# A change to a kernel

A Trainium2 kernel in raw Bass. Each change is traced through the code before it is run; then its result is given, and at the end why.

## The inputs

From the reference program:

~~~python
kernel_name = 'mk_audio_tower_d1_tok_audfeat1024_r4_a0508b'
~~~

The reference program's inputs, by name, type and shape:

~~~text
x: float32 [64, 125, 256]
L0_tok_Wd: float32 [512, 512]
L0_tok_bd: float32 [512]
L0_tok_Wp: float32 [256, 512]
L0_tok_bp: float32 [256]
L0_tok_gamma: float32 [256]
L0_tok_beta: float32 [256]
L0_attn_Wq: float32 [256, 256]
L0_attn_Wk: float32 [256, 256]
L0_attn_Wv: float32 [256, 256]
L0_attn_Wo: float32 [256, 256]
L0_attn_W_down_kv: float32 [256, 64]
L0_attn_W_up_k: float32 [64, 256]
L0_attn_W_up_v: float32 [64, 256]
L0_ffn_W1: float32 [4, 256, 1024]
L0_ffn_b1: float32 [4, 1024]
L0_ffn_W2: float32 [4, 1024, 256]
L0_ffn_b2: float32 [4, 256]
L0_ffn_Wu: float32 [256, 1]
L0_ffn_bu: float32 [1]
~~~

## The kernel

This version passes the check below. Parts that the changes do not touch are left out, as marked.

~~~python
from contextlib import ExitStack
import concourse.bass as bass
from concourse import mybir
F32 = mybir.dt.float32
F32R = mybir.dt.float32r
ALU = mybir.AluOpType
ACT = mybir.ActivationFunctionType
AX = mybir.AxisListType
P = 128
CLIPS, FRAMES, D = 64, 125, 256
S = FRAMES // 2
HALF = 64
TILES = CLIPS // 2
ROWS = 2 * S
F2D = 2 * D
HEADS, DH, LAT = 16, 16, 64
QUADS, HPQ = 4, 4
FF, EXPERTS = 1024, 4
KD, KF, KT = D // P, F2D // P, FF // P
CHUNKS, TPC = 8, TILES // 8
CW = TPC * ROWS
LN_EPS = 1e-5
CLAMP = 10000.0
SCALE_INV = 16.0
LAST_LAG = 4
PEELED = 3
WCOLS = KD * FF
PREP = 2 * WCOLS // CHUNKS
def build(nc, x, Wd, bd, Wp, bp, gamma, beta, Wq, Wk, Wv, Wo, Wdown, Wupk, Wupv,
          W1, b1, W2, b2, Wu, bu, c_ident, c_decay, c_headmask, c_gate, out):
    ctx = ExitStack()
    with ctx:
        def sem(name):
            return ctx.enter_context(nc.semaphore(name))
        def sb(name, shape, dt=F32, stack=None):
            return (stack or ctx).enter_context(nc.sbuf_tensor(name, shape, dt))
# ... lines 37 to 39 left out
        we_hi = [sb("we_hi0", [P, 2 * WCOLS], F32R)]
        we_lo = [sb("we_lo0", [P, 2 * WCOLS], F32R)]
        ident = sb("ident_sb", [P, P])
# ... lines 43 to 50 left out
        neg_bu = sb("neg_bu", [P, 1])
# ... lines 52 to 54 left out
        psum = ctx.enter_context(nc.psum_tensor("psum", [P, 8, 512], F32))
        scratch = resid[:, :, :].rearrange("p t d -> p (t d)")
        used = [0]
        def stage(cols):
            used[0] += cols
            return scratch[:, used[0] - cols:used[0]]
        wd_raw = stage(KF * F2D).rearrange("p (a b) -> p a b", a=KF)
        wp_raw = stage(KD * F2D).rearrange("p (a b) -> p a b", a=KD)
        wk_raw = stage(KD * D)
        wv_raw = stage(KD * D)
        wkv = stage(KD * D).rearrange("p (a b) -> p a b", a=KD)
        wkvT = stage(KD * D).rearrange("p (a b) -> p a b", a=KD)
        wdown = stage(KD * LAT).rearrange("p (a b) -> p a b", a=KD)
        b1_raw = stage(P)
        we_raw0 = stage(WCOLS)
        bias_raw = stage(F2D + D)
# ... lines 71 to 76 left out
        wq = sb("wq", [P, KD, D], stack=pa)
        wo = sb("wo", [P, KD, D], stack=pa)
        wkvd = sb("wkvd", [P, KD, LAT], stack=pa)
        wup = sb("wup", [LAT, 2 * D], stack=pa)
        bias2 = sb("bias2", [P, F2D + D], F32R, pa)
# ... lines 82 to 85 left out
        decay = sb("decay", [P, S], stack=pa)
# ... lines 87 to 91 left out
        ha_hi = sb("ha_hi", [P, 2 * TPC, HALF], F32R, pa)
        ha_lo = sb("ha_lo", [P, 2 * TPC, HALF], F32R, pa)
# ... lines 94 to 98 left out
        h0_stats = sb("h0_stats", [P, 6], stack=pa)
        h0_mv = sb("h0_mv", [P, 2], stack=pa)
# ... lines 101 to 111 left out
        k_exp = sb("k_exp", [P, QUADS, HPQ, S], stack=pa)
# ... lines 113 to 130 left out
        bk_f, bk_y, bk_s, bk_h, bk_x, bk_o = (0, 5, 6), 1, 3, 5, 6, 7
# ... lines 132 to 137 left out
        ps_sc_h = ps_sc.rearrange("p b (h k) -> p b h k", k=S)
# ... lines 139 to 145 left out
        ps_k = psum[:, bk_s + 1, 0:KD * P].rearrange("p (m c) -> p m c", m=KD)
        ps_pv = psum[:, bk_o, :].rearrange("p (h b e d) -> p h b e d", h=HEADS // 2, b=2, e=2)
        ps_e = psum[:, bk_y:bk_y + 2, :].rearrange("p b (j d) -> p (b j) d", j=2)
        ld_tok, ld_att, ld_small, ld_b1, ld_up = (sem(s) for s in ("ld_tok", "ld_att", "ld_small", "ld_b1", "ld_up"))
        ld_bias, ld_we0, ld_we = sem("ld_bias"), sem("ld_we0"), sem("ld_we")
        zeroed, wkv_sum, setup_pe, setup_hi, setup_lo = (sem(s) for s in ("zeroed", "wkv_sum", "setup_pe", "setup_hi", "setup_lo"))
        bias_h, bias_done, we0_hi, we0_lo = sem("bias_h"), sem("bias_done"), sem("we0_hi"), sem("we0_lo")
# ... lines 153 to 156 left out
        y_normed, y_scaled, h0_ok = sem("y_normed"), sem("y_scaled"), sem("h0_ok")
        h0_st_ok, h0_mv_ok, h0_ve_ok, h0_rstd_ok = sem("h0_st_ok"), sem("h0_mv_ok"), sem("h0_ve_ok"), sem("h0_rstd_ok")
# ... lines 159 to 161 left out
        sc_sum, sc_clipped, sc_decayed, max_ok, sc_shifted = (sem(s) for s in ("sc_sum", "sc_clipped", "sc_decayed", "max_ok", "sc_shifted"))
# ... lines 163 to 166 left out
        g_exp, g_step, w_ok = sem("g_exp"), sem("g_step"), sem("w_ok")
        f1_sum, h_ok, h_hi_ok, h_lo_ok, f2_sum = (sem(s) for s in ("f1_sum", "h_ok", "h_hi_ok", "h_lo_ok", "f2_sum"))
        h_pad, y_added, b2_added = sem("h_pad"), sem("y_added"), sem("b2_added")
        we_hi_ok, we_lo_ok, stored = sem("we_hi_ok"), sem("we_lo_ok"), sem("stored")
        N_SPLIT = KF + KF // 2
        N_SMALL = 9
        def runs(n, lag):
            return not isinstance(n, int) or 0 <= n - lag < TILES
        def wait(eng, s, n, more=0, each=1):
            if isinstance(n, int):
                count = min(n + more, TILES) * each
                if count > 0:
                    eng.wait_ge(s, count)
            else:
                eng.wait_ge(s, (n + more) * each)
        def tile_rows(t):
            return resid[:, bass.ds(t, 1), :].rearrange("p t d -> p (t d)")
        def clips_of(bank):
            return psum[:, bank, 0:CW].rearrange("p (b t) -> p b t", t=S)
        def steps(eng, step):
            for m in range(PEELED):
                for j in range(TPC):
                    step(m, j, TPC * m + j)
            with eng.Fori(PEELED, CHUNKS) as m:
                for j in range(TPC):
                    step(m, j, m * TPC + j)
            for j in range(LAST_LAG):
                step(CHUNKS, j, TILES + j)
        def ffn_in_window(m):
            return not isinstance(m, int) or m >= 2
        def older(m, age):
            return not isinstance(m, int) or m >= age
        def chunks(eng, chunk):
            chunk(0, CHUNKS - 1)
            for e in range(1, EXPERTS):
                chunk(e, 0)
                with eng.Fori(1, CHUNKS) as c:
                    chunk(e, c)
        block = ctx.enter_context(nc.Block())
        @block.sync
        def _(sp):
            for t in range(2):
                sp.dma_start(wd_raw[:, 2 * t:2 * t + 2, :], Wd.rearrange("(a p) f -> p a f", p=P)[:, 2 * t:2 * t + 2, :]).then_inc(ld_tok, 16)
            sp.dma_start(ident[:, :], c_ident).then_inc(ld_small, 16)
            sp.dma_start(wp_raw, Wp.rearrange("(a p) f -> p a f", p=P)).then_inc(ld_tok, 16)
            sp.wait_ge(zeroed, 1)
            def load_x(n):
                if not runs(n, 0):
                    return
                wait(sp, x_turned, n)
                for half in range(2):
                    rows = x[bass.ds(2 * n + half, 1), 0:2 * S, :].rearrange("a (t j) d -> (a t) (j d)", j=2)
                    for a, b in ((0, 48), (48, S)):
                        sp.dma_start(x_sb[HALF * half + a:HALF * half + b, :], rows[a:b, :]).then_inc(x_loaded, 16)
            load_x(0)
            for row in (0, 32):
                sp.dma_start(bias_raw[row:row + 1, 0:F2D], bd.rearrange("(a d) -> a d", a=1)).then_inc(ld_bias, 16)
                sp.dma_start(bias_raw[row:row + 1, F2D:], bp.rearrange("(a d) -> a d", a=1)).then_inc(ld_bias, 16)
            for src, dst in ((Wk, wk_raw), (Wv, wv_raw), (Wdown, wdown), (Wq, wq), (Wo, wo)):
                d = dst if len(dst.shape) == 3 else dst.rearrange("p (a b) -> p a b", a=KD)
                sp.dma_start(d[:, :, :], src.rearrange("(a p) f -> p a f", p=P)).then_inc(ld_att, 16)
            sp.dma_start(wup[:, 0:D], Wupk).then_inc(ld_up, 16)
            sp.dma_start(wup[:, D:], Wupv).then_inc(ld_up, 16)
            sp.dma_start(b1_raw[0:EXPERTS * KT, :], b1.rearrange("e (f p) -> (e f) p", p=P)).then_inc(ld_b1, 16)
            sp.dma_start(gamma_b[:, :], gamma.partition_broadcast(P)).then_inc(ld_small, 16)
            sp.dma_start(beta_b[:, :], beta.partition_broadcast(P)).then_inc(ld_small, 16)
            sp.dma_start(wu_b[:, :], Wu.rearrange("d o -> (d o)").partition_broadcast(P)).then_inc(ld_small, 16)
            sp.dma_start(neg_bu[:, :], bu.partition_broadcast(P)).then_inc(ld_small, 16)
            sp.dma_start(decay[:, :], c_decay).then_inc(ld_small, 16)
            sp.dma_start(headmask[:, :], c_headmask).then_inc(ld_small, 16)
            sp.dma_start(gate[:, :], c_gate).then_inc(ld_small, 16)
            sp.dma_start(b2_b[:, :, :].rearrange("p e d -> p (e d)"), b2.rearrange("e d -> (e d)").partition_broadcast(P)).then_inc(ld_small, 16)
            sp.dma_start(we_raw0.rearrange("p (k f) -> p k f", k=KD), W1[0].rearrange("(k p) f -> p k f", p=P)).then_inc(ld_we0, 16)
            def step(m, j, n):
                if isinstance(n, int) and n == 0:
                    return
                load_x(n)
                if isinstance(n, int) and n == 1:
                    sp.wait_ge(we0_lo, 1)
                    sp.dma_start(we_raw0.rearrange("p (k f) -> p k f", k=KT), W2[0].rearrange("(k p) f -> p k f", p=P)).then_inc(ld_we0, 16)
            steps(sp, step)
            sp.wait_ge(y_sum, TILES)
            for e in range(1, EXPERTS):
                if e > 1:
                    sp.wait_ge(we_lo_ok, CHUNKS * (e - 1))
                sp.dma_start(we_raw[:, 0:WCOLS].rearrange("p (k f) -> p k f", k=KD), W1[e].rearrange("(k p) f -> p k f", p=P)).then_inc(ld_we, 16)
                sp.dma_start(we_raw[:, WCOLS:].rearrange("p (k f) -> p k f", k=KT), W2[e].rearrange("(k p) f -> p k f", p=P)).then_inc(ld_we, 16)
            with sp.Fori(0, CHUNKS) as c:
                sp.wait_ge(y_added, c * TPC + TPC * ((EXPERTS - 1) * CHUNKS + 1))
                sp.wait_ge(b2_added, c * TPC + TPC * ((EXPERTS - 1) * CHUNKS + 1))
                for half in range(2):
                    for j in range(TPC):
                        o = out[bass.ds(2 * TPC * c + (2 * j + half), 1), :, :].rearrange("a t d -> (a t) d")
                        r = resid[:, bass.ds(TPC * c + j, 1), :].rearrange("p t d -> p (t d)")
                        for a, b in ((0, 48), (48, S)):
                            sp.dma_start(o[a:b, :], r[HALF * half + a:HALF * half + b, :]).then_inc(stored, 16)
            sp.wait_ge(stored, 16 * 4 * TILES)
        @block.gpsimd
        def _(pool):
            nc.gpsimd.memset(x_sb[:, :], 0.0).then_inc(zeroed, 1)
            nc.gpsimd.memset(bias2[:, :].bitcast(F32), 0.0).then_inc(zeroed, 1)
            nc.gpsimd.memset(ones[:, :].bitcast(F32), 1.0).then_inc(zeroed, 1)
            nc.gpsimd.memset(neg_half[:, :], -0.5).then_inc(zeroed, 1)
            nc.gpsimd.memset(eps[:, :], LN_EPS).then_inc(zeroed, 1)
            nc.gpsimd.memset(probs[:, :, :], 0.0).then_inc(zeroed, 1)
            nc.gpsimd.memset(q_bd[:, :, :], 0.0).then_inc(zeroed, 1)
            nc.gpsimd.memset(v_bd[:, :, :, :, :], 0.0).then_inc(zeroed, 1)
            for ha in (ha_hi, ha_lo):
                nc.gpsimd.memset(ha[:, :, S:].bitcast(F32), 0.0).then_inc(h_pad, 1)
            pool.wait_ge(ld_small, N_SMALL * 16)
            def rstd(n, mv, mv_ok, ve, ve_ok, r, r_ok):
                wait(pool, mv_ok, n, 1)
                nc.gpsimd.tensor_tensor(ve[:, :], mv[:, 1:2], eps[:, :], ALU.add).then_inc(ve_ok, 1)
                wait(pool, ve_ok, n, 1)
                nc.gpsimd.tensor_tensor(r[:, :], ve[:, :], neg_half[:, :], ALU.pow).then_inc(r_ok, 1)
            def pause():
                nc.gpsimd.tensor_tensor(tick[:, :], eps[:, :], eps[:, :], ALU.add)
            def step(m, j, n):
                if runs(n, 1):
                    h = tile_rows(n - 1)
                    wait(pool, y_normed, n - 1, 1)
                    pause()
                    nc.gpsimd.tensor_tensor(h, h, gamma_b[:, :], ALU.mult).then_inc(y_scaled, 1)
                    wait(pool, y_scaled, n - 1, 1)
                    pause()
                    nc.gpsimd.tensor_tensor(h, h, beta_b[:, :], ALU.add).then_inc(h0_ok, 1)
                if runs(n, 4):
                    rstd(n - 4, h1_mv, h1_mv_ok, h1_ve, h1_ve_ok, h1_rstd, h1_rstd_ok)
                if runs(n, 1):
                    rstd(n - 1, h0_mv, h0_mv_ok, h0_ve, h0_ve_ok, h0_rstd, h0_rstd_ok)
                if runs(n, 0):
                    rstd(n, y_mv, y_mv_ok, y_ve, y_ve_ok, y_rstd, y_rstd_ok)
                if runs(n, 1):
                    wait(pool, k_cp_ok, n - 1, 1)
                    wait(pool, sc_sum, n - 1)
                    nc.gpsimd.tensor_tensor(
                        k_exp[:, :, :, :],
                        k_cp[:, :, :].unsqueeze(2).broadcast_to([P, QUADS, HPQ, S]),
                        headmask[:, :].unsqueeze(1).unsqueeze(3).broadcast_to([P, QUADS, HPQ, S]),
                        ALU.mult).then_inc(k_exp_ok, 1)
                if isinstance(n, int) and n < 2:
                    part = slice(n * WCOLS, (n + 1) * WCOLS)
                    pool.wait_ge(we0_hi, n + 1)
                    nc.gpsimd.tensor_tensor(we_lo[0][:, part], we_raw0, we_hi[0][:, part].bitcast(F32),
                                            ALU.subtract).then_inc(we0_lo, 1)
            steps(pool, step)
            pool.wait_ge(at_sum, TILES)
            for h in (h_hi, h_lo):
                nc.gpsimd.memset(h[:, :, :, S:].bitcast(F32), 0.0).then_inc(h_pad, 1)
            for e in range(1, EXPERTS):
                with pool.Fori(0, CHUNKS) as c:
                    part = bass.ds(PREP * c, PREP)
                    pool.wait_ge(we_hi_ok, c + (CHUNKS * (e - 1) + 1))
                    nc.gpsimd.tensor_tensor(we_lo[e % 2][:, part], we_raw[:, part],
                                            we_hi[e % 2][:, part].bitcast(F32), ALU.subtract).then_inc(we_lo_ok, 1)
        @block.scalar
        def _(act):
            for k in range(N_SPLIT):
# ... lines 325 to 327 left out
                else:
                    dst = wpT_hi[:, 2 * (k - KF):2 * (k - KF) + 2, :].rearrange("p a d -> p (a d)")
                nc.scalar.activation(dst, psum[:, k, :], ACT.Copy).then_inc(setup_hi, 1)
            act.wait_ge(zeroed, 8)
            act.wait_ge(ld_bias, 64)
            nc.scalar.activation(bias2[0:1, :], bias_raw[0:1, :], ACT.Copy).then_inc(bias_h, 1)
            act.wait_ge(setup_pe, N_SPLIT + 1)
            nc.scalar.activation(wkvT[:, :, :].rearrange("p a b -> p (a b)"), psum[:, 6, :], ACT.Copy).then_inc(setup_hi, 1)
# ... lines 336 to 338 left out
            def hidden_relu(e, g, f, bank):
                act.wait_ge(f1_sum, g * KT + (f + 1))
                nc.scalar.activation(psum[:, bank, 0:CW], psum[:, bank, 0:CW], ACT.Relu,
                                     bias=b1T[:, e * KT + f:e * KT + f + 1]).then_inc(h_ok, 1)
            def hidden_hi(g, f, bank, hi, used):
                act.wait_ge(h_ok, g * KT + (f + 1))
                if not isinstance(used, int) or used > 0:
                    act.wait_ge(f2_sum, used)
                nc.scalar.activation(hi[:, :, 0:S], clips_of(bank), ACT.Copy).then_inc(h_hi_ok, 1)
            def gate_exp(c):
                act.wait_ge(logit_ok, c * TPC + TPC)
                nc.scalar.activation(u_exp[:, :], logit[:, :], ACT.Exp, bias=neg_bu[:, 0:1], scale=-1.0).then_inc(g_exp, 1)
            def step(m, j, n):
                if runs(n, 3):
# ... lines 353 to 358 left out
                if runs(n, 0):
                    wait(act, x_turned, n, 1)
                    wait(act, y_sum, n)
                    nc.scalar.activation(xT_hi[:, :, :], ps_xT, ACT.Copy).then_inc(xT_hi_ok, 1)
                if j == 0 and older(m, 2):
                    gate_exp(m - 2)
# ... lines 365 to 369 left out
                    wait(act, hid_turned, n)
                    nc.scalar.activation(hid[:, :], ps_h, ACT.Tanh).then_inc(hid_ok, 1)
                if ffn_in_window(m):
                    hidden_relu(0, m - 2, 2 * j + 1, bk_f[0])
                if runs(n, 4):
                    wait(act, xn2_turned, n - 4, 1)
                    nc.scalar.activation(
                        x2_hi[:, :, bass.ds(ROWS * (n - 4), ROWS)].rearrange("p k (b t) -> p k b t", b=2),
                        ps_x2T.rearrange("p (k b t) -> p k b t", k=KD, b=2)[:, :, :, 0:S], ACT.Copy).then_inc(x2_hi_ok, 1)
                if ffn_in_window(m):
                    hidden_hi(m - 2, 2 * j + 1, bk_f[0], ha_hi, (m - 2) * KT + (2 * j + 1))
                if runs(n, 2):
                    wait(act, sc_shifted, n - 2, 1)
                    nc.scalar.activation(probs[:, :, 0:S], probs[:, :, 0:S], ACT.Exp).then_inc(probs_ok, 1)
                if runs(n, 0):
                    wait(act, hid_turned, n, 1)
                    nc.scalar.activation(xT_hi[:, :, :], ps_hT, ACT.Copy).then_inc(hidT_hi_ok, 1)
                if runs(n, 2):
                    wait(act, v_sum, n - 2, 1)
# ... lines 389 to 396 left out
                if runs(n, 1):
                    wait(act, xn_turned, n - 1, 1)
                    wait(act, q_sum, n - 1)
                    nc.scalar.activation(xnT[:, :, :].rearrange("p k c -> p (k c)"), ps_xnT, ACT.Copy).then_inc(xnT_ok, 1)
                if runs(n, 3):
                    wait(act, o_turned, n - 3, 1)
                    wait(act, at_sum, n - 3)
                    nc.scalar.activation(oT[:, :, :].rearrange("p k c -> p (k c)"), ps_oT, ACT.Copy).then_inc(oT_ok, 1)
                if runs(n, 1):
                    wait(act, lat_sum, n - 1, 1)
                    wait(act, v_sum, n - 1)
                    wait(act, k_sum, n - 1)
                    nc.scalar.activation(latT[:, :], ps_lat, ACT.Copy).then_inc(lat_ok, 1)
                    wait(act, k_sum, n - 1, 1)
                    wait(act, k_exp_ok, n - 1)
# ... lines 412 to 422 left out
                                q_bd[HALF * clip:HALF * (clip + 1), odd::2, HALF * clip:HALF * (clip + 1)],
                                ps_q[HALF * odd:HALF * (odd + 1), :, HALF * clip:HALF * (clip + 1)], ACT.Copy)
                    last.then_inc(q_ok, 1)
                if isinstance(n, int) and n < 2:
                    act.wait_ge(ld_we0, 16 * (n + 1))
                    nc.scalar.activation(we_hi[0][:, n * WCOLS:(n + 1) * WCOLS], we_raw0, ACT.Copy).then_inc(we0_hi, 1)
            steps(act, step)
            gate_exp(CHUNKS - 1)
            act.wait_ge(at_sum, TILES)
            act.wait_ge(xn2_turned, TILES)
            act.wait_ge(g_exp, CHUNKS)
            act.wait_ge(w_ok, CHUNKS)
            def split_next(e, c):
                part = bass.ds(PREP * c, PREP)
                act.wait_ge(ld_we, 32 * (e + 1))
                if e:
                    act.wait_ge(f2_sum, KT * CHUNKS * e)
                nc.scalar.activation(we_hi[(e + 1) % 2][:, part], we_raw[:, part], ACT.Copy).then_inc(we_hi_ok, 1)
            def chunk(e, c):
                g = c + CHUNKS * e
                for f in range(KT):
                    bank = bk_f[f % 3]
                    hidden_relu(e, g, f, bank)
                    hidden_hi(g, f, bank, h_hi[:, f % 4, :, :], g * KT + (f - 3) if f >= 4 or e else 0)
                    if e == 0:
                        split_next(0, f)
                    if f == KT - 3 and 0 < e < EXPERTS - 1:
                        split_next(e, c)
            chunks(act, chunk)
        @block.vector
        def _(dve):
            for k in range(N_SPLIT):
# ... lines 455 to 457 left out
                else:
                    two = slice(2 * (k - KF), 2 * (k - KF) + 2)
                    dst = wpT_lo[:, two, :].rearrange("p a d -> p (a d)")
                    hi = wpT_hi[:, two, :].rearrange("p a d -> p (a d)")
                nc.vector.tensor_tensor(dst, psum[:, k, :], hi.bitcast(F32), ALU.subtract).then_inc(setup_lo, 1)
            dve.wait_ge(ld_att, 5 * 16)
            nc.vector.tensor_tensor(wkv[:, :, :].rearrange("p a b -> p (a b)"), wk_raw, wv_raw, ALU.add).then_inc(wkv_sum, 1)
            dve.wait_ge(zeroed, 8)
            dve.wait_ge(ld_bias, 64)
            hi32 = bias2[32:33, :]
            bias_lo = k_exp[:, :, :, :].rearrange("p c h k -> p (c h k)")[32:33, 0:F2D + D]
            nc.vector.tensor_copy(hi32, bias_raw[32:33, :]).then_inc(bias_done, 1)
            dve.wait_ge(bias_done, 1)
            nc.vector.tensor_tensor(bias_lo, bias_raw[32:33, :], hi32.bitcast(F32), ALU.subtract).then_inc(bias_done, 1)
            dve.wait_ge(bias_done, 2)
            nc.vector.tensor_copy(hi32, bias_lo).then_inc(bias_done, 1)
            dve.wait_ge(ld_small, N_SMALL * 16)
            nc.vector.tensor_scalar(neg_bu[:, :], neg_bu[:, :], -1.0, None, ALU.mult).then_inc(g_step, 1)
            def hidden_lo(g, f, bank, hi, lo):
                dve.wait_ge(h_hi_ok, g * KT + (f + 1))
                nc.vector.tensor_tensor(lo[:, :, 0:S], clips_of(bank), hi[:, :, 0:S].bitcast(F32), ALU.subtract).then_inc(h_lo_ok, 1)
            def weight(e, t):
                return w_gate[:, e, :][:, bass.ds(t, 1)]
            def add_output(e, c, g):
                dve.wait_ge(b2_added, g * TPC + TPC)
                dve.wait_ge(f2_sum, g * KT + KT)
                for j in range(TPC):
                    t = tile_rows(c * TPC + j)
                    nc.vector.scalar_tensor_tensor(out=t, in0=ps_e[:, j, :], scalar=weight(e, c * TPC + j), in1=t,
                                                   op0=ALU.mult, op1=ALU.add).then_inc(y_added, 1)
            def add_bias(e, t, g):
                if not isinstance(g, int) or g > 0:
                    dve.wait_ge(y_added, g * TPC)
                nc.vector.scalar_tensor_tensor(out=tile_rows(t), in0=b2_b[:, e, :], scalar=weight(e, t), in1=tile_rows(t),
                                               op0=ALU.mult, op1=ALU.add).then_inc(b2_added, 1)
            def gate_weights(c):
                dve.wait_ge(g_exp, c + 1)
                nc.vector.tensor_scalar(u_den[:, :], u_exp[:, :], 1.0, None, ALU.add).then_inc(g_step, 1)
                dve.wait_ge(g_step, c * 3 + 2)
                nc.vector.reciprocal(u[:, :], u_den[:, :]).then_inc(g_step, 1)
                dve.wait_ge(g_step, c * 3 + 3)
                for e in range(EXPERTS):
                    last = nc.vector.tensor_scalar(w_step[:, e, :], u[:, :], gate[:, e:e + 1],
                                                   gate[:, EXPERTS + e:EXPERTS + e + 1], ALU.is_gt, ALU.mult)
                last.then_inc(g_step, 1)
                dve.wait_ge(g_step, c * 3 + 4)
                nc.vector.tensor_tensor(w_gate[:, :, bass.ds(c * TPC, TPC)], w_step[:, :, :],
                                        u[:, :].unsqueeze(1).broadcast_to([P, EXPERTS, TPC]), ALU.mult).then_inc(w_ok, 1)
            def step(m, j, n):
                if runs(n, 1):
                    wait(dve, y_rstd_ok, n - 1, 1)
                    if isinstance(n, int) and n == 1:
                        dve.wait_ge(setup_hi, N_SPLIT + 3)
                        dve.wait_ge(setup_pe, N_SPLIT + 2)
                    nc.vector.tensor_scalar(tile_rows(n - 1), ps_y, y_mv[:, 0:1], y_rstd[:, 0:1],
                                            ALU.subtract, ALU.mult).then_inc(y_normed, 1)
                if j == 0 and older(m, 3):
                    add_output(0, m - 3, m - 3)
                if runs(n, 4):
                    wait(dve, h1_ok, n - 4, 1)
                if runs(n, 0):
                    wait(dve, xT_hi_ok, n, 1)
                    nc.vector.tensor_tensor(xT_lo[:, :, :], ps_xT, xT_hi[:, :, :].bitcast(F32), ALU.subtract).then_inc(xT_lo_ok, 1)
                if runs(n, 4):
                    nc.vector.bn_stats(h1_stats[:, :], tile_rows(n - 4)).then_inc(h1_st_ok, 1)
                    wait(dve, h1_st_ok, n - 4, 1)
                if ffn_in_window(m):
                    hidden_lo(m - 2, 2 * j, bk_f[0], ha_hi, ha_lo)
                if runs(n, 4):
                    nc.vector.bn_aggr(h1_mv[:, :], h1_stats[:, :]).then_inc(h1_mv_ok, 1)
                if runs(n, 2):
                    wait(dve, sc_sum, n - 2, 1)
                    nc.vector.tensor_scalar(ps_sc, ps_sc, -CLAMP * SCALE_INV, CLAMP * SCALE_INV,
                                            ALU.max, ALU.min).then_inc(sc_clipped, 1)
                if runs(n, 1):
                    wait(dve, h0_ok, n - 1, 1)
                if runs(n, 2):
                    wait(dve, sc_clipped, n - 2, 1)
                    nc.vector.tensor_tensor(ps_sc_h, ps_sc_h,
                                            decay[:, :].unsqueeze(1).unsqueeze(1).broadcast_to([P, 2, 2 * HPQ, S]),
                                            ALU.mult).then_inc(sc_decayed, 1)
                if runs(n, 1):
                    nc.vector.bn_stats(h0_stats[:, :], tile_rows(n - 1)).then_inc(h0_st_ok, 1)
                    wait(dve, h0_st_ok, n - 1, 1)
                if runs(n, 4):
                    wait(dve, h1_rstd_ok, n - 4, 1)
                    wait(dve, xn2_turned, n - 4)
                    nc.vector.tensor_scalar(xn2[:, :], tile_rows(n - 4), h1_mv[:, 0:1], h1_rstd[:, 0:1],
                                            ALU.subtract, ALU.mult).then_inc(xn2_ok, 1)
                if runs(n, 1):
                    nc.vector.bn_aggr(h0_mv[:, :], h0_stats[:, :]).then_inc(h0_mv_ok, 1)
                if runs(n, 2):
                    wait(dve, sc_decayed, n - 2, 1)
                    nc.vector.tensor_reduce(row_max[:, :].rearrange("p (b h) -> p b h", b=2), ps_sc_h, AX.X, ALU.max).then_inc(max_ok, 1)
                    wait(dve, max_ok, n - 2, 1)
                    wait(dve, p_turned, n - 2)
                    nc.vector.tensor_tensor(
                        probs[:, :, 0:S].rearrange("p (b h) k -> p b h k", b=2), ps_sc_h,
                        row_max[:, :].rearrange("p (b h) -> p b h", b=2).unsqueeze(3).broadcast_to([P, 2, 2 * HPQ, S]),
                        ALU.subtract).then_inc(sc_shifted, 1)
                if ffn_in_window(m):
                    hidden_lo(m - 2, 2 * j + 1, bk_f[0], ha_hi, ha_lo)
                if runs(n, 4):
                    wait(dve, x2_hi_ok, n - 4, 1)
                    cols = bass.ds(ROWS * (n - 4), ROWS)
                    nc.vector.tensor_tensor(
                        x2_lo[:, :, cols].rearrange("p k (b t) -> p k b t", b=2),
                        ps_x2T.rearrange("p (k b t) -> p k b t", k=KD, b=2)[:, :, :, 0:S],
                        x2_hi[:, :, cols].rearrange("p k (b t) -> p k b t", b=2).bitcast(F32),
                        ALU.subtract).then_inc(x2_lo_ok, 1)
                if runs(n, 3):
                    wait(dve, pv_sum, n - 3, 1)
# ... lines 570 to 610 left out
                if runs(n, 3):
                    wait(dve, at_sum, n - 3, 1)
                    nc.vector.tensor_tensor(tile_rows(n - 3), ps_at, tile_rows(n - 3), ALU.add).then_inc(h1_ok, 1)
            steps(dve, step)
            gate_weights(CHUNKS - 1)
            dve.wait_ge(at_sum, TILES)
            dve.wait_ge(xn2_turned, TILES)
            def chunk(e, c):
                g = c + CHUNKS * e
                if e and isinstance(c, int):
                    add_output(e - 1, CHUNKS - 1, g - 1)
                else:
                    add_output(e, c - 1, g - 1)
                for f in range(KT):
                    hidden_lo(g, f, bk_f[f % 3], h_hi[:, f % 4, :, :], h_lo[:, f % 4, :, :])
                    if f >= TPC:
                        add_bias(e, c * TPC + (f - TPC), g)
            chunks(dve, chunk)
            add_output(EXPERTS - 1, CHUNKS - 1, CHUNKS * EXPERTS - 1)
        @block.tensor
        def _(pe):
            pe.wait_ge(ld_tok, 3 * 16)
            pe.wait_ge(ld_small, N_SMALL * 16)
            for k in range(KF):
                for g in range(KF):
                    last = nc.tensor.transpose(psum[:, k, g * P:(g + 1) * P], wd_raw[:, g, k * P:(k + 1) * P], ident[:, :])
                last.then_inc(setup_pe, 1)
            for k2 in range(KF // 2):
                for i in range(2):
                    for d in range(KD):
                        k = 2 * k2 + i
# ... lines 642 to 644 left out
            pe.wait_ge(wkv_sum, 1)
            pe.wait_ge(ld_b1, 16)
            for j in range(KD):
                for i in range(KD):
                    nc.tensor.transpose(psum[:, 6, (KD * j + i) * P:(KD * j + i + 1) * P], wkv[:, i, j * P:(j + 1) * P], ident[:, :])
            nb = EXPERTS * KT
            nc.tensor.transpose(psum[:, 7, 0:nb], b1_raw[0:nb, :], ident[0:nb, 0:nb]).then_inc(setup_pe, 1)
            pe.wait_ge(setup_hi, N_SPLIT + 2)
            for i in range(KD):
                for j in range(KD):
                    last = nc.tensor.matmul(psum[:, 7, 128 + i * LAT:128 + (i + 1) * LAT], wkvT[:, j, i * P:(i + 1) * P],
                                            wdown[:, j, :], start=(j == 0), stop=(j == KD - 1))
            last.then_inc(setup_pe, 1)
            pe.wait_ge(setup_lo, N_SPLIT)
            pe.wait_ge(setup_hi, N_SPLIT + 3)
            pe.wait_ge(bias_h, 1)
            pe.wait_ge(bias_done, 3)
            pe.wait_ge(ld_up, 32)
            def split_product(dst, lhs_hi, lhs_lo, rhs_hi, rhs_lo, first, last):
                nc.tensor.matmul(dst, lhs_hi, rhs_hi, start=first, stop=False)
                nc.tensor.matmul(dst, lhs_hi, rhs_lo, start=False, stop=False)
                return nc.tensor.matmul(dst, lhs_lo, rhs_hi, start=False, stop=last)
            def first_layer(e, g, c, f, bank, free):
                if not isinstance(free, int) or free > 0:
                    pe.wait_ge(h_lo_ok, free)
                w_hi = we_hi[e % 2][:, 0:WCOLS].rearrange("p (k f) -> p k f", k=KD)
                w_lo = we_lo[e % 2][:, 0:WCOLS].rearrange("p (k f) -> p k f", k=KD)
                cols, feats = bass.ds(c * CW, CW), slice(f * P, (f + 1) * P)
                for k in range(KD):
                    last = split_product(psum[:, bank, 0:CW], w_hi[:, k, feats], w_lo[:, k, feats],
                                         x2_hi[:, k, cols], x2_lo[:, k, cols], k == 0, k == KD - 1)
                last.then_inc(f1_sum, 1)
            def rows_of(h, j):
                return h[:, 2 * j:2 * j + 2, :].rearrange("p b t -> p (b t)")
            def second_layer(e, g, f, hi, lo):
                pe.wait_ge(h_lo_ok, g * KT + (f + 1))
                if f == 0 and (not isinstance(g, int) or g > 0):
                    pe.wait_ge(y_added, g * TPC)
                w_hi = we_hi[e % 2][:, WCOLS:].rearrange("p (k d) -> p k d", k=KT)
                w_lo = we_lo[e % 2][:, WCOLS:].rearrange("p (k d) -> p k d", k=KT)
                for j in range(TPC):
                    last = split_product(ps_e[:, j, :], rows_of(hi, j), rows_of(lo, j), w_hi[:, f, :], w_lo[:, f, :],
                                         f == 0 and j % 2 == 0, f == KT - 1 and j % 2 == 1)
                last.then_inc(f2_sum, 1)
            def step(m, j, n):
                ffn, g = ffn_in_window(m), m - 2
                if runs(n, 3):
                    wait(pe, probs_ok, n - 3, 1)
                    wait(pe, lat_ok, n - 2, 1)
                    wait(pe, v_ok, n - 3, 1)
# ... lines 695 to 717 left out
                if runs(n, 0):
                    wait(pe, xT_lo_ok, n, 1)
                    wait(pe, y_normed, n)
                    nc.tensor.matmul(ps_h, ones[:, :], bias2[:, 0:F2D], start=True, stop=False)
                    for k in range(KF):
                        last = split_product(ps_h, xT_hi[:, k, :], xT_lo[:, k, :], wdT_hi[:, k, :], wdT_lo[:, k, :],
                                             False, k == KF - 1)
                    last.then_inc(hid_sum, 1)
                if ffn:
                    first_layer(0, g, g, 2 * j + 1, bk_f[0], g * KT + (2 * j + 1))
                if runs(n, 4):
                    wait(pe, xn2_ok, n - 4, 1)
                    if runs(n, 0):
                        wait(pe, xT_lo_ok, n, 1)
                    for k in range(KD):
                        last = nc.tensor.transpose(ps_x2T[:, k * P:(k + 1) * P], xn2[:, k * P:(k + 1) * P], ident[:, :])
                    last.then_inc(xn2_turned, 1)
                if ffn:
                    second_layer(0, g, 2 * j, ha_hi, ha_lo)
                if runs(n, 3):
                    wait(pe, pT_ok, n - 3, 1)
# ... lines 739 to 796 left out
                                                    start=(k == 0), stop=(k == KD - 1))
                    last.then_inc(q_sum, 1)
                if isinstance(m, int) and m == 1 and j == TPC - 1:
                    pe.wait_ge(we0_lo, 2)
                    pe.wait_ge(h_pad, 2)
            steps(pe, step)
            pe.wait_ge(h1_ok, TILES)
            pe.wait_ge(x2_lo_ok, TILES)
            pe.wait_ge(y_normed, TILES)
            pe.wait_ge(h_pad, 4)
            def chunk(e, c):
                g = c + CHUNKS * e
                if e:
                    pe.wait_ge(we_lo_ok, CHUNKS * e)
                for f in range(3):
                    first_layer(e, g, c, f, bk_f[f], g * KT)
                for f in range(KT):
                    second_layer(e, g, f, h_hi[:, f % 4, :, :], h_lo[:, f % 4, :, :])
                    if f + 3 < KT:
                        first_layer(e, g, c, f + 3, bk_f[f % 3], g * KT + (f + 1))
            chunks(pe, chunk)
_INS = ['x', 'L0_tok_Wd', 'L0_tok_bd', 'L0_tok_Wp', 'L0_tok_bp', 'L0_tok_gamma', 'L0_tok_beta', 'L0_attn_Wq',
        'L0_attn_Wk', 'L0_attn_Wv', 'L0_attn_Wo', 'L0_attn_W_down_kv', 'L0_attn_W_up_k', 'L0_attn_W_up_v',
        'L0_ffn_W1', 'L0_ffn_b1', 'L0_ffn_W2', 'L0_ffn_b2', 'L0_ffn_Wu', 'L0_ffn_bu']
_OUT = (CLIPS, S, D)
def constants():
    import numpy as np
    row = np.arange(P) % HALF
    decay = np.exp(np.float32(-0.01 * 0.01) * np.abs(row[:, None] - np.arange(S)[None, :]).astype(np.float32))
    headmask = (row[:, None] // DH == np.arange(HPQ)[None, :]).astype(np.float32)
    step = (np.arange(EXPERTS)[None, :] - row[:, None]) % EXPERTS + 1
    gate = np.concatenate([np.where(step == 1, -1.0, (step - 1) / EXPERTS), 1.0 / step], axis=1)
    return {"c_ident": np.eye(P, dtype=np.float32), "c_decay": (decay / np.float32(SCALE_INV)).astype(np.float32),
            "c_headmask": headmask, "c_gate": gate.astype(np.float32)}
def kernel(**inputs):
# ... lines 832 to 838 left out
    for name in _INS + list(tables):
        a = _np.ascontiguousarray(tables[name] if name in tables else inputs[name])
        arrays[f"in_{name}_dram"] = a
        args.append(nc.dram_tensor(f"in_{name}_dram", a.shape, _mybir.dt.from_np(a.dtype), kind="ExternalInput").ap())
    args.append(nc.dram_tensor("out_0_dram", _OUT, F32, kind="ExternalOutput").ap())
# ... lines 844 to 847 left out
~~~

## The check

Each version is built for the chip and then run in the instruction-level simulator with its race detector on. The run must end, and the outputs must be finite and agree with the reference within bounds. A version can fail by a data race, a semaphore race, a deadlock, NaN or inf, wrong values, a read of memory that it has not written, or a refusal by the build. The simulator fills memory that was never written with NaN and refuses most reads of bytes that still belong to an earlier tile.

## Change 1, to the kernel above

~~~diff
--- before.py
+++ after.py
@@ -146,7 +146,8 @@
         ps_k = psum[:, bk_s + 1, 0:KD * P].rearrange("p (m c) -> p m c", m=KD)
         ps_pv = psum[:, bk_o, :].rearrange("p (h b e d) -> p h b e d", h=HEADS // 2, b=2, e=2)
         ps_e = psum[:, bk_y:bk_y + 2, :].rearrange("p b (j d) -> p (b j) d", j=2)
-        ld_tok, ld_att, ld_small, ld_b1, ld_up = (sem(s) for s in ("ld_tok", "ld_att", "ld_small", "ld_b1", "ld_up"))
+        ld_ident, ld_wd, ld_wp, ld_kv, ld_down = (sem(s) for s in ("ld_ident", "ld_wd", "ld_wp", "ld_kv", "ld_down"))
+        ld_att, ld_small, ld_b1, ld_up = (sem(s) for s in ("ld_att", "ld_small", "ld_b1", "ld_up"))
         ld_bias, ld_we0, ld_we = sem("ld_bias"), sem("ld_we0"), sem("ld_we")
         zeroed, wkv_sum, setup_pe, setup_hi, setup_lo = (sem(s) for s in ("zeroed", "wkv_sum", "setup_pe", "setup_hi", "setup_lo"))
         bias_h, bias_done, we0_hi, we0_lo = sem("bias_h"), sem("bias_done"), sem("we0_hi"), sem("we0_lo")
@@ -169,7 +170,7 @@
         h_pad, y_added, b2_added = sem("h_pad"), sem("y_added"), sem("b2_added")
         we_hi_ok, we_lo_ok, stored = sem("we_hi_ok"), sem("we_lo_ok"), sem("stored")
         N_SPLIT = KF + KF // 2
-        N_SMALL = 9
+        N_SMALL = 8
         def runs(n, lag):
             return not isinstance(n, int) or 0 <= n - lag < TILES
         def wait(eng, s, n, more=0, each=1):
@@ -194,6 +195,16 @@
                 step(CHUNKS, j, TILES + j)
         def ffn_in_window(m):
             return not isinstance(m, int) or m >= 2
+        PARTS = 2 * TPC
+        def part0(n):
+            return slice(n * 2 * WCOLS // PARTS, (n + 1) * 2 * WCOLS // PARTS)
+        def raw_part(n):
+            a = n % (PARTS // 2) * 2 * WCOLS // PARTS
+            return we_raw0[:, a:a + 2 * WCOLS // PARTS]
+        def drains(m):
+            return isinstance(m, int) and m == CHUNKS
+        def bank_of(m, f):
+            return bk_h if drains(m) and f % 2 else bk_f[0]
         def older(m, age):
             return not isinstance(m, int) or m >= age
         def chunks(eng, chunk):
@@ -205,10 +216,10 @@
         block = ctx.enter_context(nc.Block())
         @block.sync
         def _(sp):
+            sp.dma_start(ident[:, :], c_ident).then_inc(ld_ident, 16)
             for t in range(2):
-                sp.dma_start(wd_raw[:, 2 * t:2 * t + 2, :], Wd.rearrange("(a p) f -> p a f", p=P)[:, 2 * t:2 * t + 2, :]).then_inc(ld_tok, 16)
-            sp.dma_start(ident[:, :], c_ident).then_inc(ld_small, 16)
-            sp.dma_start(wp_raw, Wp.rearrange("(a p) f -> p a f", p=P)).then_inc(ld_tok, 16)
+                sp.dma_start(wd_raw[:, 2 * t:2 * t + 2, :], Wd.rearrange("(a p) f -> p a f", p=P)[:, 2 * t:2 * t + 2, :]).then_inc(ld_wd, 16)
+            sp.dma_start(wp_raw, Wp.rearrange("(a p) f -> p a f", p=P)).then_inc(ld_wp, 16)
             sp.wait_ge(zeroed, 1)
             def load_x(n):
                 if not runs(n, 0):
@@ -222,12 +233,12 @@
             for row in (0, 32):
                 sp.dma_start(bias_raw[row:row + 1, 0:F2D], bd.rearrange("(a d) -> a d", a=1)).then_inc(ld_bias, 16)
                 sp.dma_start(bias_raw[row:row + 1, F2D:], bp.rearrange("(a d) -> a d", a=1)).then_inc(ld_bias, 16)
-            for src, dst in ((Wk, wk_raw), (Wv, wv_raw), (Wdown, wdown), (Wq, wq), (Wo, wo)):
+            sp.dma_start(b1_raw[0:EXPERTS * KT, :], b1.rearrange("e (f p) -> (e f) p", p=P)).then_inc(ld_b1, 16)
+            for src, dst, done in ((Wk, wk_raw, ld_kv), (Wv, wv_raw, ld_kv), (Wdown, wdown, ld_down), (Wq, wq, ld_att), (Wo, wo, ld_att)):
                 d = dst if len(dst.shape) == 3 else dst.rearrange("p (a b) -> p a b", a=KD)
-                sp.dma_start(d[:, :, :], src.rearrange("(a p) f -> p a f", p=P)).then_inc(ld_att, 16)
+                sp.dma_start(d[:, :, :], src.rearrange("(a p) f -> p a f", p=P)).then_inc(done, 16)
             sp.dma_start(wup[:, 0:D], Wupk).then_inc(ld_up, 16)
             sp.dma_start(wup[:, D:], Wupv).then_inc(ld_up, 16)
-            sp.dma_start(b1_raw[0:EXPERTS * KT, :], b1.rearrange("e (f p) -> (e f) p", p=P)).then_inc(ld_b1, 16)
             sp.dma_start(gamma_b[:, :], gamma.partition_broadcast(P)).then_inc(ld_small, 16)
             sp.dma_start(beta_b[:, :], beta.partition_broadcast(P)).then_inc(ld_small, 16)
             sp.dma_start(wu_b[:, :], Wu.rearrange("d o -> (d o)").partition_broadcast(P)).then_inc(ld_small, 16)
@@ -241,8 +252,8 @@
                 if isinstance(n, int) and n == 0:
                     return
                 load_x(n)
-                if isinstance(n, int) and n == 1:
-                    sp.wait_ge(we0_lo, 1)
+                if isinstance(n, int) and n == PARTS // 2:
+                    sp.wait_ge(we0_lo, PARTS // 2)
                     sp.dma_start(we_raw0.rearrange("p (k f) -> p k f", k=KT), W2[0].rearrange("(k p) f -> p k f", p=P)).then_inc(ld_we0, 16)
             steps(sp, step)
             sp.wait_ge(y_sum, TILES)
@@ -273,6 +284,13 @@
             nc.gpsimd.memset(v_bd[:, :, :, :, :], 0.0).then_inc(zeroed, 1)
             for ha in (ha_hi, ha_lo):
                 nc.gpsimd.memset(ha[:, :, S:].bitcast(F32), 0.0).then_inc(h_pad, 1)
+            pool.wait_ge(ld_bias, 64)
+            hi32 = bias2[32:33, :]
+            pool.wait_ge(zeroed, 8)
+            pool.wait_ge(h_pad, 2)
+            nc.gpsimd.tensor_copy(hi32, bias_raw[32:33, :]).then_inc(bias_done, 1)
+            pool.wait_ge(bias_done, 1)
+            nc.gpsimd.tensor_tensor(hi32, bias_raw[32:33, :], hi32.bitcast(F32), ALU.subtract).then_inc(bias_done, 1)
             pool.wait_ge(ld_small, N_SMALL * 16)
             def rstd(n, mv, mv_ok, ve, ve_ok, r, r_ok):
                 wait(pool, mv_ok, n, 1)
@@ -304,10 +322,9 @@
                         k_cp[:, :, :].unsqueeze(2).broadcast_to([P, QUADS, HPQ, S]),
                         headmask[:, :].unsqueeze(1).unsqueeze(3).broadcast_to([P, QUADS, HPQ, S]),
                         ALU.mult).then_inc(k_exp_ok, 1)
-                if isinstance(n, int) and n < 2:
-                    part = slice(n * WCOLS, (n + 1) * WCOLS)
+                if isinstance(n, int) and n < PARTS:
                     pool.wait_ge(we0_hi, n + 1)
-                    nc.gpsimd.tensor_tensor(we_lo[0][:, part], we_raw0, we_hi[0][:, part].bitcast(F32),
+                    nc.gpsimd.tensor_tensor(we_lo[0][:, part0(n)], raw_part(n), we_hi[0][:, part0(n)].bitcast(F32),
                                             ALU.subtract).then_inc(we0_lo, 1)
             steps(pool, step)
             pool.wait_ge(at_sum, TILES)
@@ -370,14 +387,14 @@
                     wait(act, hid_turned, n)
                     nc.scalar.activation(hid[:, :], ps_h, ACT.Tanh).then_inc(hid_ok, 1)
                 if ffn_in_window(m):
-                    hidden_relu(0, m - 2, 2 * j + 1, bk_f[0])
+                    hidden_relu(0, m - 2, 2 * j + 1, bank_of(m, 2 * j + 1))
                 if runs(n, 4):
                     wait(act, xn2_turned, n - 4, 1)
                     nc.scalar.activation(
                         x2_hi[:, :, bass.ds(ROWS * (n - 4), ROWS)].rearrange("p k (b t) -> p k b t", b=2),
                         ps_x2T.rearrange("p (k b t) -> p k b t", k=KD, b=2)[:, :, :, 0:S], ACT.Copy).then_inc(x2_hi_ok, 1)
                 if ffn_in_window(m):
-                    hidden_hi(m - 2, 2 * j + 1, bk_f[0], ha_hi, (m - 2) * KT + (2 * j + 1))
+                    hidden_hi(m - 2, 2 * j + 1, bank_of(m, 2 * j + 1), ha_hi, (m - 2) * KT + (2 * j + 1))
                 if runs(n, 2):
                     wait(act, sc_shifted, n - 2, 1)
                     nc.scalar.activation(probs[:, :, 0:S], probs[:, :, 0:S], ACT.Exp).then_inc(probs_ok, 1)
@@ -423,9 +440,9 @@
                                 q_bd[HALF * clip:HALF * (clip + 1), odd::2, HALF * clip:HALF * (clip + 1)],
                                 ps_q[HALF * odd:HALF * (odd + 1), :, HALF * clip:HALF * (clip + 1)], ACT.Copy)
                     last.then_inc(q_ok, 1)
-                if isinstance(n, int) and n < 2:
-                    act.wait_ge(ld_we0, 16 * (n + 1))
-                    nc.scalar.activation(we_hi[0][:, n * WCOLS:(n + 1) * WCOLS], we_raw0, ACT.Copy).then_inc(we0_hi, 1)
+                if isinstance(n, int) and n < PARTS:
+                    act.wait_ge(ld_we0, 16 if n < PARTS // 2 else 32)
+                    nc.scalar.activation(we_hi[0][:, part0(n)], raw_part(n), ACT.Copy).then_inc(we0_hi, 1)
             steps(act, step)
             gate_exp(CHUNKS - 1)
             act.wait_ge(at_sum, TILES)
@@ -460,19 +477,8 @@
                     dst = wpT_lo[:, two, :].rearrange("p a d -> p (a d)")
                     hi = wpT_hi[:, two, :].rearrange("p a d -> p (a d)")
                 nc.vector.tensor_tensor(dst, psum[:, k, :], hi.bitcast(F32), ALU.subtract).then_inc(setup_lo, 1)
-            dve.wait_ge(ld_att, 5 * 16)
+            dve.wait_ge(ld_kv, 32)
             nc.vector.tensor_tensor(wkv[:, :, :].rearrange("p a b -> p (a b)"), wk_raw, wv_raw, ALU.add).then_inc(wkv_sum, 1)
-            dve.wait_ge(zeroed, 8)
-            dve.wait_ge(ld_bias, 64)
-            hi32 = bias2[32:33, :]
-            bias_lo = k_exp[:, :, :, :].rearrange("p c h k -> p (c h k)")[32:33, 0:F2D + D]
-            nc.vector.tensor_copy(hi32, bias_raw[32:33, :]).then_inc(bias_done, 1)
-            dve.wait_ge(bias_done, 1)
-            nc.vector.tensor_tensor(bias_lo, bias_raw[32:33, :], hi32.bitcast(F32), ALU.subtract).then_inc(bias_done, 1)
-            dve.wait_ge(bias_done, 2)
-            nc.vector.tensor_copy(hi32, bias_lo).then_inc(bias_done, 1)
-            dve.wait_ge(ld_small, N_SMALL * 16)
-            nc.vector.tensor_scalar(neg_bu[:, :], neg_bu[:, :], -1.0, None, ALU.mult).then_inc(g_step, 1)
             def hidden_lo(g, f, bank, hi, lo):
                 dve.wait_ge(h_hi_ok, g * KT + (f + 1))
                 nc.vector.tensor_tensor(lo[:, :, 0:S], clips_of(bank), hi[:, :, 0:S].bitcast(F32), ALU.subtract).then_inc(h_lo_ok, 1)
@@ -504,6 +510,9 @@
                 nc.vector.tensor_tensor(w_gate[:, :, bass.ds(c * TPC, TPC)], w_step[:, :, :],
                                         u[:, :].unsqueeze(1).broadcast_to([P, EXPERTS, TPC]), ALU.mult).then_inc(w_ok, 1)
             def step(m, j, n):
+                if isinstance(n, int) and n == 1:
+                    dve.wait_ge(ld_small, N_SMALL * 16)
+                    nc.vector.tensor_scalar(neg_bu[:, :], neg_bu[:, :], -1.0, None, ALU.mult).then_inc(g_step, 1)
                 if runs(n, 1):
                     wait(dve, y_rstd_ok, n - 1, 1)
                     if isinstance(n, int) and n == 1:
@@ -529,26 +538,27 @@
                     wait(dve, sc_sum, n - 2, 1)
                     nc.vector.tensor_scalar(ps_sc, ps_sc, -CLAMP * SCALE_INV, CLAMP * SCALE_INV,
                                             ALU.max, ALU.min).then_inc(sc_clipped, 1)
-                if runs(n, 1):
-                    wait(dve, h0_ok, n - 1, 1)
-                if runs(n, 2):
-                    wait(dve, sc_clipped, n - 2, 1)
-                    nc.vector.tensor_tensor(ps_sc_h, ps_sc_h,
-                                            decay[:, :].unsqueeze(1).unsqueeze(1).broadcast_to([P, 2, 2 * HPQ, S]),
-                                            ALU.mult).then_inc(sc_decayed, 1)
-                if runs(n, 1):
-                    nc.vector.bn_stats(h0_stats[:, :], tile_rows(n - 1)).then_inc(h0_st_ok, 1)
-                    wait(dve, h0_st_ok, n - 1, 1)
                 if runs(n, 4):
                     wait(dve, h1_rstd_ok, n - 4, 1)
                     wait(dve, xn2_turned, n - 4)
                     nc.vector.tensor_scalar(xn2[:, :], tile_rows(n - 4), h1_mv[:, 0:1], h1_rstd[:, 0:1],
                                             ALU.subtract, ALU.mult).then_inc(xn2_ok, 1)
                 if runs(n, 1):
-                    nc.vector.bn_aggr(h0_mv[:, :], h0_stats[:, :]).then_inc(h0_mv_ok, 1)
+                    wait(dve, h0_ok, n - 1, 1)
+                if runs(n, 2):
+                    wait(dve, sc_clipped, n - 2, 1)
+                    nc.vector.tensor_tensor(ps_sc_h, ps_sc_h,
+                                            decay[:, :].unsqueeze(1).unsqueeze(1).broadcast_to([P, 2, 2 * HPQ, S]),
+                                            ALU.mult).then_inc(sc_decayed, 1)
+                if runs(n, 1):
+                    nc.vector.bn_stats(h0_stats[:, :], tile_rows(n - 1)).then_inc(h0_st_ok, 1)
+                    wait(dve, h0_st_ok, n - 1, 1)
                 if runs(n, 2):
                     wait(dve, sc_decayed, n - 2, 1)
                     nc.vector.tensor_reduce(row_max[:, :].rearrange("p (b h) -> p b h", b=2), ps_sc_h, AX.X, ALU.max).then_inc(max_ok, 1)
+                if runs(n, 1):
+                    nc.vector.bn_aggr(h0_mv[:, :], h0_stats[:, :]).then_inc(h0_mv_ok, 1)
+                if runs(n, 2):
                     wait(dve, max_ok, n - 2, 1)
                     wait(dve, p_turned, n - 2)
                     nc.vector.tensor_tensor(
@@ -556,7 +566,7 @@
                         row_max[:, :].rearrange("p (b h) -> p b h", b=2).unsqueeze(3).broadcast_to([P, 2, 2 * HPQ, S]),
                         ALU.subtract).then_inc(sc_shifted, 1)
                 if ffn_in_window(m):
-                    hidden_lo(m - 2, 2 * j + 1, bk_f[0], ha_hi, ha_lo)
+                    hidden_lo(m - 2, 2 * j + 1, bank_of(m, 2 * j + 1), ha_hi, ha_lo)
                 if runs(n, 4):
                     wait(dve, x2_hi_ok, n - 4, 1)
                     cols = bass.ds(ROWS * (n - 4), ROWS)
@@ -629,12 +639,13 @@
             add_output(EXPERTS - 1, CHUNKS - 1, CHUNKS * EXPERTS - 1)
         @block.tensor
         def _(pe):
-            pe.wait_ge(ld_tok, 3 * 16)
-            pe.wait_ge(ld_small, N_SMALL * 16)
+            pe.wait_ge(ld_ident, 16)
+            pe.wait_ge(ld_wd, 32)
             for k in range(KF):
                 for g in range(KF):
                     last = nc.tensor.transpose(psum[:, k, g * P:(g + 1) * P], wd_raw[:, g, k * P:(k + 1) * P], ident[:, :])
                 last.then_inc(setup_pe, 1)
+            pe.wait_ge(ld_wp, 16)
             for k2 in range(KF // 2):
                 for i in range(2):
                     for d in range(KD):
@@ -650,6 +661,7 @@
             nb = EXPERTS * KT
             nc.tensor.transpose(psum[:, 7, 0:nb], b1_raw[0:nb, :], ident[0:nb, 0:nb]).then_inc(setup_pe, 1)
             pe.wait_ge(setup_hi, N_SPLIT + 2)
+            pe.wait_ge(ld_down, 16)
             for i in range(KD):
                 for j in range(KD):
                     last = nc.tensor.matmul(psum[:, 7, 128 + i * LAT:128 + (i + 1) * LAT], wkvT[:, j, i * P:(i + 1) * P],
@@ -658,8 +670,7 @@
             pe.wait_ge(setup_lo, N_SPLIT)
             pe.wait_ge(setup_hi, N_SPLIT + 3)
             pe.wait_ge(bias_h, 1)
-            pe.wait_ge(bias_done, 3)
-            pe.wait_ge(ld_up, 32)
+            pe.wait_ge(bias_done, 2)
             def split_product(dst, lhs_hi, lhs_lo, rhs_hi, rhs_lo, first, last):
                 nc.tensor.matmul(dst, lhs_hi, rhs_hi, start=first, stop=False)
                 nc.tensor.matmul(dst, lhs_hi, rhs_lo, start=False, stop=False)
@@ -688,6 +699,9 @@
                 last.then_inc(f2_sum, 1)
             def step(m, j, n):
                 ffn, g = ffn_in_window(m), m - 2
+                if isinstance(n, int) and n == 1:
+                    pe.wait_ge(ld_att, 32)
+                    pe.wait_ge(ld_up, 32)
                 if runs(n, 3):
                     wait(pe, probs_ok, n - 3, 1)
                     wait(pe, lat_ok, n - 2, 1)
@@ -724,7 +738,11 @@
                                              False, k == KF - 1)
                     last.then_inc(hid_sum, 1)
                 if ffn:
-                    first_layer(0, g, g, 2 * j + 1, bk_f[0], g * KT + (2 * j + 1))
+                    if drains(m) and j == 0:
+                        pe.wait_ge(y_normed, TILES)
+                    first_layer(0, g, g, 2 * j + 1, bank_of(m, 2 * j + 1), g * KT + (2 * j + (0 if drains(m) else 1)))
+                    if drains(m):
+                        second_layer(0, g, 2 * j, ha_hi, ha_lo)
                 if runs(n, 4):
                     wait(pe, xn2_ok, n - 4, 1)
                     if runs(n, 0):
@@ -732,7 +750,7 @@
                     for k in range(KD):
                         last = nc.tensor.transpose(ps_x2T[:, k * P:(k + 1) * P], xn2[:, k * P:(k + 1) * P], ident[:, :])
                     last.then_inc(xn2_turned, 1)
-                if ffn:
+                if ffn and not drains(m):
                     second_layer(0, g, 2 * j, ha_hi, ha_lo)
                 if runs(n, 3):
                     wait(pe, pT_ok, n - 3, 1)
@@ -797,7 +815,7 @@
                                                     start=(k == 0), stop=(k == KD - 1))
                     last.then_inc(q_sum, 1)
                 if isinstance(m, int) and m == 1 and j == TPC - 1:
-                    pe.wait_ge(we0_lo, 2)
+                    pe.wait_ge(we0_lo, PARTS)
                     pe.wait_ge(h_pad, 2)
             steps(pe, step)
             pe.wait_ge(h1_ok, TILES)
~~~

### Trace

1. The hunks in order, no judgement:
- `ld_tok` becomes `ld_ident, ld_wd, ld_wp`. `ld_kv, ld_down` are split from `ld_att`. `N_SMALL` goes 9 to 8.
- New helpers: `PARTS`, `part0`, `raw_part`, `drains`, `bank_of`.
- SP: identity first, `b1` earlier, and W2[0] at `n == PARTS // 2`.
- Pool: row 32 of `bias2` is now built there, and the `we_lo[0]` split runs in eight parts.
- ACT: odd features use `bank_of`, and `we_hi[0]` is split in eight parts.
- DVE: bias work removed, `neg_bu` moved to n = 1, `xn2` moved up, h0 `bn_aggr` moved down, odd `hidden_lo` uses `bank_of`.
- PE: new load waits, `bias_done` 2, a drain order for the feed-forward, and `we0_lo` PARTS.

2. Load counts. On `ld_small`, gamma, beta, Wu, bu, decay, headmask, gate and b2 remain: 8 x 16, matching `N_SMALL = 8`. The two Wd loads give `ld_wd` 32 and Wp gives `ld_wp` 16. Wk and Wv give `ld_kv` 32, Wdown gives `ld_down` 16, Wq and Wo give `ld_att` 32. Every wait on these semaphores asks for the full total of the DMAs on it, so the Trainium skill's DMA page, which warns that a partial count does not tell which bytes have landed, is respected.

3. Does a reader now lack its load? PE's opening transposes read `wd_raw` and `ident`, both waited. `ld_wp` precedes the Wp loop (partly left out). `wkv` passes through `ld_kv` and `wkv_sum`. `wdown` is waited before its matmul. `wq`, `wo` and `wup` are waited at n = 1. `q_sum` and k carry lag 1, since ACT waits `q_sum, n - 1` and `k_sum, n - 1, 1`, so step 0 has no visible user. On DVE, `decay` first appears at n = 2, after the n = 1 `ld_small` wait. Pool keeps its own wait for gamma, beta and headmask.

4. Bias on Pool. Eight memsets raise `zeroed` to 8, two raise `h_pad` to 2, and four DMAs raise `ld_bias` to 64; all are waited. `tensor_copy(hi32, ...)` makes `bias_done` 1, waited before the subtract that reads and overwrites the same row. Both operands are in SBUF at partition 32, and PSUM is not touched. Each element is read and replaced at its own address, and the F32R output holds the residual. PE waits `bias_done, 2`, exactly two increments. ACT writes row 0 only, after `zeroed` 8. The `k_exp` scratch use vanishes with its block.

5. DVE lost its `zeroed` wait; who orders its first write of `probs` at n = 2 behind the Pool memset? Pool now runs `pool.wait_ge(zeroed, 8)` before any `rstd`, and DVE's step 1 waits `y_rstd_ok`. That chain closes it.

6. Eight-part split. WCOLS = 2 x 1024 = 2048, TPC = 4, PARTS = 8, so each part is 4096/8 = 512 columns. At n = 0, destination 0:512 and raw 0:512; n = 3: 1536:2048 in both; n = 4: 2048:2560 against raw 0:512; n = 7: 3584:4096 against raw 1536:2048. ACT waits `ld_we0` 16 for n < 4 and 32 after. W2 overwrites only after `we0_lo` 4, each part of which followed `we0_hi`, so both readers are finished.

7. Does the longer life of `we_raw0` meet `resid` writes? Stage offsets: 2048, 3072, 3584, 4096, 4608, 5120, 5248, 5376, then `we_raw0` 5376:7424 and `bias_raw` 7424:8192. At 256 columns per tile, `we_raw0` covers tiles 21 to 28. DVE writes tile 21 at step 22, behind Pool's `y_rstd_ok` of step 21; the last raw read is in step 7. No overlap.

8. Can the split deadlock? SP at n = 4 issues `load_x(4)` first, then waits for Pool's step 3, which needs nothing from x(5). PE's wait for `we0_lo` 8 stands at the end of step 7. Pool's and ACT's printed waits in step 7 name tiles that PE serves up to step 7: `sc_sum`, `k_sum`, `q_sum`, `y_sum`. No printed wait needs PE step 8. PEELED = 3 makes n = 0..11 integers, so all eight parts are emitted.

9. `neg_bu` at n = 1 still gives the first `g_step`, so the `c * 3 + 2` counts hold. `gate_exp(0)` waits `logit_ok` 4, which belongs to later steps. The logit lines are left out.

10. DVE reorder. `xn2` waits `h1_rstd_ok`, and Pool reaches that rstd after h0 scaling, which needs only `y_normed`, issued first in DVE's step. `h1_mv_ok` also comes earlier. No cycle. h0 `bn_aggr` follows the `h0_st_ok` wait and precedes later h0 use; `max_ok` is still waited before the subtract.

11. Drain, m = 8, g = 6, n = 32..35. Odd features go to bank 5. ACT relu, ACT hi and DVE lo all use `bank_of`; even features stay in bank 0. PE waits `h_lo_ok` at 48 + 2j: for j = 1 that is 50, so f = 1 has left bank 5; for j = 3 it is 54, so f = 5 has left. The next chunk waits 56.

12. Who holds bank 5 before f = 1? `ps_h` has bank name `bk_h`, and its matmul waits `y_normed, n`, which suggests `ps_y` shares it. `pe.wait_ge(y_normed, TILES)` covers the last tile; tanh(31) preceded it through the hidden product. The post-window chunk, which also uses bank 5, waits that semaphore too. Views on lines 132 to 145 are partly left out, so a further tenant of bank 5 at lag 1 to 3 cannot be excluded from print.

13. Drain order on PE: first(2j+1), second(2j), then the xn2 transpose. second(2j) waits `h_lo_ok` 49 + 2j, from `hidden_lo(2j)`, which DVE issues before `xn2`. ACT's `hidden_hi(2j+1)` waits `f2_sum` 49 + 2j, now met sooner. At j = 0, second(0) needs `y_added` 24, given by `add_output(0, 5, 5)` in DVE's step 32, whose `f2_sum` 48 comes from m = 7. No cycle. The transpose still sits behind the same `h_lo_ok` count as before.

14. Weighing: no fault follows from printed lines. The riskiest new access is the odd feature's write to bank 5 in the drain, closed by the `y_normed, TILES` wait and the 2j count; the residual doubt is an unprinted tenant. The forecast is a pass.

Verdict before the run: it passes the check (chance of passing: 84 in 100).

### Result

The version passed the check.

## Why change 1 passed

A near version failed with a data race:

~~~text
RaceCondition: Serialization hazard (Pool instruction with Q7 core 2 writing SBUF partitions 32-47 then Pool instruction with Q7 core 0 writing SBUF partitions 32-47): the earlier instruction is Pool instruction #14 and engine Pool is only synchronized with Pool instructions through #12 when the current instruction issues; two Q7 cores both reading, or both writing, the same 16 SBUF partitions at the same time can corrupt data and hang the Pool engine (seen on trn2 hardware). Make the Pool engine wait for the earlier instruction's completion before it issues the current one.
Earlier instruction:
[cut]
~~~

From that version to this one:

~~~diff
--- before.py
+++ after.py
@@ -288,4 +288,5 @@
             hi32 = bias2[32:33, :]
             pool.wait_ge(zeroed, 8)
+            pool.wait_ge(h_pad, 2)
             nc.gpsimd.tensor_copy(hi32, bias_raw[32:33, :]).then_inc(bias_done, 1)
             pool.wait_ge(bias_done, 1)
~~~

The weakest place is the bias residual that moved from DVE to Pool. `nc.gpsimd.tensor_copy(hi32, bias_raw[32:33, :])` starts at partition 32, so counted from the operand's start, core 0 serves it. The `ha_hi` and `ha_lo` memsets before it cover all 128 partitions from 0, so core 2 serves partitions 32-47 there.

The rule, from the message, is that two Q7 cores must not both write the same 16 partitions unless Pool waits for the earlier instruction. The Trainium skill's GPSIMD page likewise says consecutive Pool instructions are no barrier between cores.

`pool.wait_ge(zeroed, 8)` covers only the memsets that increment `zeroed`. The `ha_hi` and `ha_lo` memsets come after them and increment `h_pad`. Without `pool.wait_ge(h_pad, 2)`, the near version was synchronized through #12 while #14 was open. Those are likely the eighth `zeroed` memset and the second `h_pad` memset, with the copy as the later instruction. The buffers differ; the shared partitions are the hazard.

The next pair starts at partition 32 twice and has `pool.wait_ge(bias_done, 1)` between. Before the change the copy ran on DVE, so this Pool pair did not exist.

On a chip. No chip run of this version is shown, and a pass in the simulator leaves that open.

The trace in hindsight. Step 4 decided the place: it counted "two raise `h_pad` to 2" and found the wait. One detail is false: step 1 derives `ld_ident` from `ld_tok`, but the identity load was on `ld_small` before, which is why `N_SMALL` drops to 8; the counts in step 2 are right all the same.

Its reasons are incomplete, though. It treats the `h_pad` wait as one of several satisfied counts and never says what it prevents, since `ha_hi` and `ha_lo` share no bytes with `bias2`. The shift of cores between a start at 0 and a start at 32 is missing, as is the return to start 0 in `rstd`, which lies behind PE's `pe.wait_ge(bias_done, 2)` through the y product; the lines producing `y_mv_ok` are left out.

Steps 9 and 12 rest partly on left-out lines. The pass settles, for the simulator, step 12's doubt about another tenant of bank 5.

To carry over. When work moves to Pool on an operand that starts at partition 32, check that a Pool wait or an explicit drain covers every earlier Pool instruction that also reads (if the new one reads) or also writes (if it writes) those partitions from another start, even in unrelated buffers and on a different semaphore.
